# Second-layer expert tiles: the carried columns of a gathered row tile move to their own ring, and the row buffers reload on new conditions

A Trainium2 kernel in raw Bass, reviewed for correctness before it was run.

## The reference

~~~python
import numpy as np
import jax
import jax.numpy as jnp
def _softmax(x, axis=-1):
    return jax.nn.softmax(x, axis=axis)
def _gelu(x):
    return jax.nn.gelu(x, approximate=True)
def _silu(x):
    return jax.nn.silu(x)
def _sigmoid(x):
    return jax.nn.sigmoid(x)
def _layernorm(x, axis=-1, eps=1e-05):
    m = jnp.mean(x, axis=axis, keepdims=True)
    v = jnp.var(x, axis=axis, keepdims=True)
    return (x - m) / jnp.sqrt(v + eps)
def _scatter_add(tgt, idx, src, axis=0):
    return tgt.at[idx].add(src)
def _segment_sum(src, seg, n):
    return jax.ops.segment_sum(src, seg, n)
kernel_name = 'mk_xattn_ffn_d2_seqx_r8_43cfa1'
def setup_inputs(seed: int=0):
    np.random.seed(seed)
    _w = jnp.asarray
    def _rec_inputs():
        import jax
        import jax.numpy as jnp
        _rk = jax.random.key(seed)
        x = 0.0003765 + 1 * jax.random.normal(jax.random.fold_in(_rk, 1), (16, 128, 128), jnp.float32)
        _lenS = 128 - jax.random.randint(jax.random.fold_in(_rk, 7), (16,), 0, max(1, 128 // 4) + 1, jnp.int32)
        _lenS2 = 77 - jax.random.randint(jax.random.fold_in(_rk, 8), (16,), 0, max(1, 77 // 4) + 1, jnp.int32)
        _ctx_1024P = jax.random.normal(jax.random.fold_in(_rk, 11), (16, 16, 128), jnp.float32)
        _ctx_1024c = jax.random.dirichlet(jax.random.fold_in(_rk, 511), 0.3 * jnp.ones((16,), jnp.float32), (16, 77))
        _ctx_1024t = jnp.einsum('bsk,bkd->bsd', _ctx_1024c, _ctx_1024P)
        _ctx_1024t = _ctx_1024t * jax.lax.rsqrt(jnp.mean(jnp.square(_ctx_1024t)) + 1e-12) * 0.953939
        ctx_1024 = -0.000292821 + 1.00034 * (_ctx_1024t + 0.3 * jax.random.normal(jax.random.fold_in(_rk, 611), (16, 77, 128), jnp.float32))
        _validS = jnp.arange(128)[None, :] < _lenS[:, None]
        _validS2 = jnp.arange(77)[None, :] < _lenS2[:, None]
        _causal = jnp.tril(jnp.ones((128, 128), dtype=bool))
        mask_Bx1xSxS2_ik1 = jnp.where(jnp.broadcast_to(_validS2[:, None, None, :], (16, 1, 128, 77)), 1, 0).astype(jnp.int32)
        mask_1x1xSxS2_if1 = jnp.where(jnp.ones((1, 1, 128, 77), dtype=bool), 1, 0).astype(jnp.int32)
        return (x, ctx_1024, mask_Bx1xSxS2_ik1, mask_1x1xSxS2_if1)
    x, ctx_1024, mask_Bx1xSxS2_ik1, mask_1x1xSxS2_if1 = _rec_inputs()
    def _L0_xattn_setup():
        import jax, jax.numpy as jnp
        import numpy as np
        EMBED = 128
        HEADS = 16
        HEAD_DIM = EMBED // HEADS
        key = jax.random.key(seed)
        ks = jax.random.split(key, 6)
        N, S, E = (2, 256, EMBED)
        value = jax.random.normal(ks[0], (N, S, E), dtype=jnp.float32)
        k = jax.random.normal(ks[1], (N, S, E), dtype=jnp.float32)
        q = jax.random.normal(ks[2], (N, S, E), dtype=jnp.float32)
        mask = jax.random.randint(ks[3], (N, 1, S, S), 0, 2, dtype=jnp.int32)
        W_fc = jax.random.normal(ks[4], (E, E), dtype=jnp.float32) * (1.0 / np.sqrt(E))
        b_fc = jax.random.normal(ks[5], (E,), dtype=jnp.float32) * 0.01
        return {'value': value, 'key': k, 'query': q, 'mask': mask, 'W_fc': W_fc, 'b_fc': b_fc}
    _L0_xattn_all = _L0_xattn_setup()
    _L0_xattn_in = {k: v for k, v in _L0_xattn_all.items() if k in ('W_fc', 'b_fc')}
    del _L0_xattn_all
    def _L0_ffn_setup():
        import jax, jax.numpy as jnp
        import numpy as np
        B, T, D, H, E = (4, 256, 128, 256, 8)
        TOP_K = int(E * 0.25)
        key = jax.random.key(seed)
        ks = jax.random.split(key, 6)
        x = jax.random.normal(ks[0], (B, T, D), dtype=jnp.float32)
        gate = jax.random.normal(ks[1], (D, E), dtype=jnp.float32)
        W1 = jax.random.normal(ks[2], (E, D, H), dtype=jnp.float32) * D ** (-0.5)
        b1 = jnp.zeros((E, H), dtype=jnp.float32)
        W2 = jax.random.normal(ks[3], (E, H, D), dtype=jnp.float32) * H ** (-0.5)
        b2 = jnp.zeros((E, D), dtype=jnp.float32)
        return {'x': x, 'gate': gate, 'W1': W1, 'b1': b1, 'W2': W2, 'b2': b2}
    _L0_ffn_all = _L0_ffn_setup()
    _L0_ffn_in = {k: v for k, v in _L0_ffn_all.items() if k in ('gate', 'W1', 'b1', 'W2', 'b2')}
    del _L0_ffn_all
    def _L1_xattn_setup():
        import jax, jax.numpy as jnp
        import numpy as np
        import math
        H = 16
        D_MODEL = 128
        B, S = (2, 256)
        key = jax.random.key(seed)
        ks = jax.random.split(key, 7)
        q = jax.random.normal(ks[0], (B, S, D_MODEL), dtype=jnp.float32)
        k = jax.random.normal(ks[1], (B, S, D_MODEL), dtype=jnp.float32)
        v = jax.random.normal(ks[2], (B, S, D_MODEL), dtype=jnp.float32)
        mask = jnp.ones((1, 1, S, S), dtype=jnp.int32)
        sc = 1.0 / math.sqrt(D_MODEL)
        W_Q = jax.random.normal(ks[3], (D_MODEL, D_MODEL), dtype=jnp.float32) * sc
        W_K = jax.random.normal(ks[4], (D_MODEL, D_MODEL), dtype=jnp.float32) * sc
        W_V = jax.random.normal(ks[5], (D_MODEL, D_MODEL), dtype=jnp.float32) * sc
        W_T = jax.random.normal(ks[6], (D_MODEL, D_MODEL), dtype=jnp.float32) * sc
        return {'q': q, 'k': k, 'v': v, 'mask': mask, 'W_Q': W_Q, 'W_K': W_K, 'W_V': W_V, 'W_T': W_T}
    _L1_xattn_all = _L1_xattn_setup()
    _L1_xattn_in = {k: v for k, v in _L1_xattn_all.items() if k in ('W_Q', 'W_K', 'W_V', 'W_T')}
    del _L1_xattn_all
    def _L1_ffn_setup():
        import jax, jax.numpy as jnp
        import numpy as np
        NUM_EXPERTS = 8
        N_EMBD = 128
        D_FF = 4 * N_EMBD
        B, S = (4, 256)
        key = jax.random.key(seed)
        ks = jax.random.split(key, 6)
        x = jax.random.normal(ks[0], (B, S, N_EMBD), dtype=jnp.float32)
        gate_w = jax.random.normal(ks[1], (N_EMBD, NUM_EXPERTS), dtype=jnp.float32) * 0.02
        w1 = jax.random.normal(ks[2], (NUM_EXPERTS, N_EMBD, D_FF), dtype=jnp.float32) * 0.02
        b1 = jnp.zeros((NUM_EXPERTS, D_FF), dtype=jnp.float32)
        w2 = jax.random.normal(ks[3], (NUM_EXPERTS, D_FF, N_EMBD), dtype=jnp.float32) * 0.02
        b2 = jnp.zeros((NUM_EXPERTS, N_EMBD), dtype=jnp.float32)
        return {'x': x, 'gate_w': gate_w, 'w1': w1, 'b1': b1, 'w2': w2, 'b2': b2}
    _L1_ffn_all = _L1_ffn_setup()
    _L1_ffn_in = {k: v for k, v in _L1_ffn_all.items() if k in ('gate_w', 'w1', 'b1', 'w2', 'b2')}
    del _L1_ffn_all
    return {'x': x, 'ctx_1024': ctx_1024, 'mask_Bx1xSxS2_ik1': mask_Bx1xSxS2_ik1, 'mask_1x1xSxS2_if1': mask_1x1xSxS2_if1, 'L0_xattn_W_fc': _L0_xattn_in['W_fc'], 'L0_xattn_b_fc': _L0_xattn_in['b_fc'], 'L0_ffn_gate': _L0_ffn_in['gate'], 'L0_ffn_W1': _L0_ffn_in['W1'], 'L0_ffn_b1': _L0_ffn_in['b1'], 'L0_ffn_W2': _L0_ffn_in['W2'], 'L0_ffn_b2': _L0_ffn_in['b2'], 'L1_xattn_W_Q': _L1_xattn_in['W_Q'], 'L1_xattn_W_K': _L1_xattn_in['W_K'], 'L1_xattn_W_V': _L1_xattn_in['W_V'], 'L1_xattn_W_T': _L1_xattn_in['W_T'], 'L1_ffn_gate_w': _L1_ffn_in['gate_w'], 'L1_ffn_w1': _L1_ffn_in['w1'], 'L1_ffn_b1': _L1_ffn_in['b1'], 'L1_ffn_w2': _L1_ffn_in['w2'], 'L1_ffn_b2': _L1_ffn_in['b2']}
def reference(x, ctx_1024, mask_Bx1xSxS2_ik1, mask_1x1xSxS2_if1, L0_xattn_W_fc, L0_xattn_b_fc, L0_ffn_gate, L0_ffn_W1, L0_ffn_b1, L0_ffn_W2, L0_ffn_b2, L1_xattn_W_Q, L1_xattn_W_K, L1_xattn_W_V, L1_xattn_W_T, L1_ffn_gate_w, L1_ffn_w1, L1_ffn_b1, L1_ffn_w2, L1_ffn_b2):
    import jax
    import jax.numpy as jnp
    def _L0_xattn_ref(value, key, query, mask, W_fc, b_fc):
        import jax, jax.numpy as jnp
        import numpy as np
        EMBED = 128
        HEADS = 16
        HEAD_DIM = EMBED // HEADS
        N, Sq, E = query.shape
        Sk = key.shape[1]
        Sv = value.shape[1]
        v = value.reshape(N, Sv, HEADS, HEAD_DIM)
        k = key.reshape(N, Sk, HEADS, HEAD_DIM)
        q = query.reshape(N, Sq, HEADS, HEAD_DIM)
        energy = jnp.einsum('nqhd,nkhd->nhqk', q, k)
        energy = jnp.where(mask == 0, jnp.float32(-1e+20), energy)
        attention = jax.nn.softmax(energy / jnp.sqrt(jnp.float32(E)), axis=3)
        out = jnp.einsum('nhql,nlhd->nqhd', attention, v).reshape(N, Sq, E)
        out = out @ W_fc.T + b_fc
        return out
    def _L0_ffn_ref(x, gate, W1, b1, W2, b2):
        import jax, jax.numpy as jnp
        import numpy as np
        B, T, D, H, E = (4, 256, 128, 256, 8)
        TOP_K = int(E * 0.25)
        raw_gate = jax.nn.softmax(jnp.einsum('btd,de->bte', x, gate), axis=-1)
        topk_scores, topk_idx = jax.lax.top_k(raw_gate, TOP_K)
        mask = jax.nn.one_hot(topk_idx, E, dtype=raw_gate.dtype).sum(axis=-2)
        gate_topk = mask * raw_gate
        gate_topk = gate_topk / jnp.maximum(gate_topk.sum(axis=-1, keepdims=True), 1e-12)
        h = jax.nn.relu(jnp.einsum('btd,edh->beth', x, W1) + b1[None, :, None, :])
        expert_out = jnp.einsum('beth,ehd->betd', h, W2) + b2[None, :, None, :]
        out = jnp.einsum('bte,betd->btd', gate_topk, expert_out)
        return out
    def _L1_xattn_ref(q, k, v, mask, W_Q, W_K, W_V, W_T):
        import jax, jax.numpy as jnp
        import numpy as np
        import math
        H = 16
        D_MODEL = 128
        B, S = (2, 256)
        def split_heads(x):
            Bq, Sq, Dq = x.shape
            return x.reshape(Bq, Sq, H, Dq // H).transpose(0, 2, 1, 3)
        Q = split_heads(q @ W_Q)
        K = split_heads(k @ W_K)
        V = split_heads(v @ W_V)
        d_k = Q.shape[-1]
        score = jnp.einsum('bhqd,bhkd->bhqk', Q, K) / math.sqrt(d_k)
        score = jnp.where(mask == 0, jnp.float32(-1000000000.0), score)
        attn = jax.nn.softmax(score, axis=-1)
        out = jnp.einsum('bhqk,bhkd->bhqd', attn, V)
        out = out.transpose(0, 2, 1, 3).reshape(q.shape[0], q.shape[1], D_MODEL)
        return out @ W_T
    def _L1_ffn_ref(x, gate_w, w1, b1, w2, b2):
        import jax, jax.numpy as jnp
        import numpy as np
        NUM_EXPERTS = 8
        N_EMBD = 128
        D_FF = 4 * N_EMBD
        B, S = (4, 256)
        Bb, Ss, D = x.shape
        x_flat = x.reshape(-1, D)
        router_logits = x_flat @ gate_w
        router_probs = jax.nn.softmax(router_logits, axis=-1)
        expert_idx = jnp.argmax(router_probs, axis=-1)
        expert_w = jnp.take_along_axis(router_probs, expert_idx[:, None], axis=1)[:, 0]
        out = jnp.zeros_like(x_flat)
        for e in range(NUM_EXPERTS):
            h = jax.nn.gelu(x_flat @ w1[e] + b1[e], approximate=False)
            y = h @ w2[e] + b2[e]
            sel = expert_idx == e
            out = out + jnp.where(sel, expert_w, 0.0)[:, None] * y
        return out.reshape(Bb, Ss, D)
    x = x + _L0_xattn_ref(ctx_1024, ctx_1024, _layernorm(x, axis=-1), mask_Bx1xSxS2_ik1, L0_xattn_W_fc, L0_xattn_b_fc)
    x = x + _L0_ffn_ref(_layernorm(x, axis=-1), L0_ffn_gate, L0_ffn_W1, L0_ffn_b1, L0_ffn_W2, L0_ffn_b2)
    x = x + _L1_xattn_ref(_layernorm(x, axis=-1), ctx_1024, ctx_1024, mask_1x1xSxS2_if1, L1_xattn_W_Q, L1_xattn_W_K, L1_xattn_W_V, L1_xattn_W_T)
    x = x + _L1_ffn_ref(_layernorm(x, axis=-1), L1_ffn_gate_w, L1_ffn_w1, L1_ffn_b1, L1_ffn_w2, L1_ffn_b2)
    return x
_drawn_inputs = setup_inputs
def setup_inputs(seed=0):
    import zlib
    import numpy as np
    out = dict(_drawn_inputs(seed))
    spreads = {'L0_ffn_b1': (0.0, 0.1),
     'L0_ffn_b2': (0.0, 0.1),
     'L1_ffn_b1': (0.0, 0.8),
     'L1_ffn_b2': (0.0, 0.649)}
    factors = {'L1_ffn_gate_w': 4.217, 'L1_ffn_w1': 8.0, 'L1_ffn_w2': 8.0}
    for name, (base, spread) in spreads.items():
        noise = np.random.default_rng([zlib.crc32(name.encode()), seed]).standard_normal(out[name].shape)
        drawn = base * np.exp(spread * noise) if base else spread * noise
        out[name] = jnp.asarray(drawn.astype(out[name].dtype))
    for name, factor in factors.items():
        out[name] = (out[name] * factor).astype(out[name].dtype)
    return out
~~~

## The kernel before

This version passed the check below.

Parts that the change does not touch are left out, as marked.

~~~python
from contextlib import ExitStack
import concourse.bass as bass
from concourse import mybir
F32 = mybir.dt.float32
BF16 = mybir.dt.bfloat16
I32 = mybir.dt.int32
U32 = mybir.dt.uint32
ALU = mybir.AluOpType
ACT = mybir.ActivationFunctionType
AX_X = mybir.AxisListType.X
P = 128
NB = 16
D = 128
NH = 16
DH = D // NH
NK = 77
G = 4
J = NH // G
GK = J * NK
E = 8
QT = 4
REGION = NB * P + P
SPARE = E * REGION
MASKED = 1e20
EPS = 1e-5
FF = (256, 512)
TOPK = (2, 1)
TILES = tuple(NB * k + E - 1 for k in TOPK)
EBITS = E.bit_length() - 1
WORD = 6
NW = tuple(t // 4 + 2 for t in TILES)
ROW_LEN = (D, 2 * D + 2)
SCALE = (float(D) ** -0.5, float(DH) ** -0.5)
def wait(eng, sem, value):
    if not isinstance(value, int) or value > 0:
        eng.wait_ge(sem, value)
def here(b):
    return not isinstance(b, int) or 0 <= b < NB
def build(nc, x, ctx_in, mask0, mask1, wfc, bfc, gate0, w1_0, b1_0, w2_0, b2_0,
          wq, wk, wv, wt, gate1, w1_1, b1_1, w2_1, b2_1, out):
    xs = [nc.dram_tensor(f"sorted_rows{l}", (SPARE + P, ROW_LEN[l]), F32).ap() for l in range(2)]
    ys = nc.dram_tensor("sorted_outputs", (TILES[0] * P, D), F32).ap()
    out_rows = out.rearrange("b p d -> (b p) d")
    with ExitStack() as stack:
        def sb(name, shape, dt=F32):
            return stack.enter_context(nc.sbuf_tensor(name, shape, dt))
        def pb(name, shape, dt=F32):
            return stack.enter_context(nc.psum_tensor(name, shape, dt))
        def sem(name):
            return stack.enter_context(nc.semaphore(name))
        X = sb("X", [P, NB, D])
# ... lines 52 to 95 left out
        Q = sb("Q", [P, 2, G, P])
# ... lines 97 to 99 left out
        KB = sb("KB", [P, 2, GK])
        VP = sb("VP", [NK, 2, G, 160])
        M = sb("M", [P, 2, 2 * J])
        SB = sb("SB", [P, 2 * GK])
        PR = sb("PR", [P, 2, 2 * GK])
        PT = sb("PT", [NK, 2, NH * P])
        SUM = sb("SUM", [P, 2, NH])
        R = sb("R", [P, NH])
        RX = sb("RX", [P, D])
        RT = sb("RT", [P, P])
        OT = sb("OT", [P, 2, P])
        XR = sb("XR", [P, NB, ROW_LEN[1]])
        xg = sb("xg", [P, 2, D])
        xgT = sb("xgT", [P, 2, P])
        LG = sb("LG", [P, QT, E])
# ... lines 115 to 120 left out
        val = sb("val", [P, 2, QT])
        eq = sb("eq", [P, QT, E])
        rank = sb("rank", [P, QT, E])
        first = sb("first", [P, QT])
        OH = sb("OH", [P, 2, NB, E])
        prob2 = sb("prob2", [P, QT, E])
        gden = sb("gden", [P, QT])
        OHB = sb("OHB", [P, QT, E], BF16)
        ohsum = sb("ohsum", [P, E])
        OHacc = sb("OHacc", [P, E], BF16)
        pos = sb("pos", [P, QT, E])
        posk = sb("posk", [P, QT, E])
        POSF = sb("POSF", [P, 2, NB])
        IDX = [sb(f"IDX{l}", [P, 2, NB], I32) for l in range(2)]
        IDXG = sb("IDXG", [P, 2, NB], I32)
        GV = sb("GV", [P, 2, NB])
        cnt = sb("cnt", [P, E])
        cnti = sb("cnti", [P, E], I32)
        nti = sb("nti", [P, E], I32)
        ntf = sb("ntf", [P, E])
        cum = sb("cum", [P, 4, 4 + E])
        ge = sb("ge", [1, max(TILES), E - 1])
        gen = sb("gen", [1, max(TILES), E - 1])
        tef = sb("tef", [1, 4 * max(NW) + WORD - 1])
        packf = sb("packf", [1, max(NW)])
        startf = sb("startf", [1, max(TILES)])
        tel = sb("tel", [1, max(TILES)])
        validf = sb("validf", [1, max(TILES)])
        offf = sb("offf", [1, max(TILES)])
        rowf = sb("rowf", [1, max(TILES)])
        shift = sb("shift", [P, E])
        moved = sb("moved", [P, NB, E])
        movedr = sb("movedr", [P, NB])
        fillf = sb("fillf", [1, E])
        TE = [sb(f"TE{l}", [1, NW[l]], I32) for l in range(2)]
        ROW = [sb(f"ROW{l}", [1, TILES[l]], I32) for l in range(2)]
        FILL = [sb(f"FILL{l}", [1, E], I32) for l in range(2)]
        xt = sb("xt", [P, 4, ROW_LEN[1]])
        xtT = sb("xtT", [P, 2, P])
        H = sb("H", [P, 2, max(FF)])
        HT = sb("HT", [P, 2, max(FF)])
        Y = sb("Y", [P, 4, D])
        Ytok = sb("Ytok", [P, 4], I32)
        YG = sb("YG", [P, 4, 2, D])
        S = pb("S", [P, G, 512])
        PTp = pb("PTp", [P, 2, 512])
        A = pb("A", [P, 512])
        B = pb("B", [P, 512])
        names = ("w_ok proj_ld wfc_ld mask_ld bias_ld bias_split bias_parts pool_chain ident_ok consts_ok "
                 "a_full a_read b_full b_read bias_ok vp_ok "
                 "combined comb_part st1_ok mv1_ok ve1_ok rstd1_ok xn_ok "
                 "s_ok m_ok sub_ok sum_ok exp_ok pt_ok pt_used kb_ok recip_ok rx_ok pv_done "
                 "st2_ok mv2_ok ve2_ok rstd2_ok xn2_ok xg_ok r1 rexp_ok r2 r3  ohb_ok idx_ok tab tables_ok idxg_ok "
                 "scattered filled xtT_ok xtT_used h_ok h_used hT_ok hT_used y_ok y_used held q_zero fill_ok").split()
        s = {n: sem(n) for n in names}
        ctx_ld = [sem(f"ctx_ld{i}") for i in range(4)]
        x_ld = [sem(f"x_ld{i}") for i in range(2)]
        xt_ld = [sem(f"xt_ld{i}") for i in range(4)]
        y_st = [sem(f"y_st{i}") for i in range(4)]
        out_st = [sem(f"out_st{i}") for i in range(4)]
        gath = [sem(f"gath{i}") for i in range(4)]
        block = stack.enter_context(nc.Block())
        R1N, R2N, R3N, TABN = 2, (18, 9), (7, 4), (34, 24)
        W_ALL = 16 * 2 * (1 + E)
        FIRST, LAST = -3, NB + 4
        def over_batches(eng, l, body):
            for b in range(FIRST, 4):
                body(l, b, b % 4, b // 4)
            with eng.Fori(1, 3) as i:
                for k in range(4):
                    body(l, i * 4 + k, k, i)
            for b in range(NB - 4, LAST):
                body(l, b, b % 4, b // 4)
        def over_tiles(eng, l, body, lead, lag):
            n = TILES[l]
            top = (n - lead) // 4 * 4
            for r in range(-lead, 4):
                body(l, r, r % 4, r // 4)
            with eng.Fori(1, top // 4) as i:
                for k in range(4):
                    body(l, i * 4 + k, k, i)
            for r in range(top, n + lag):
                body(l, r, r % 4, r // 4)
        def tile_here(l, r):
            return not isinstance(r, int) or 0 <= r < TILES[l]
        def fill_up(eng, l, experts):
            for e in experts:
                row = eng.value_load(FILL[l][0:1, e:e + 1], min_val=0, max_val=SPARE)
                eng.dma_start(xs[l][bass.ds(row, P), :], zeros[:, 0:ROW_LEN[l]]).then_inc(s["filled"], 16)
        T0 = (0, TILES[0])
        SLOT0 = ([0] * 4, [len(range(k, TILES[0], 4)) for k in range(4)])
        def a_uses(l, b):
            return ((["xc"] if here(b + 2) else []) + (["qkv"] if l and (here(b + 2) or here(b + 1)) else [])
                    + (["gl"] if here(b) or here(b - 2) or here(b - 3) else []))
        def b_uses(l, b):
            return ((["pv", "proj"] if here(b - 1) else [])
# ... lines 217 to 236 left out
        def _(sp):
            xv = x.rearrange("b p d -> p b d")
            sp.dma_start(X[:, 0:4, :], xv[:, 0:4, :]).then_inc(x_ld[0], 16)
            def load_ctx(l, b, k):
                n = NB * l + b
                wait(sp, s["kb_ok"], n - 3)
                wait(sp, s["vp_ok"], n - 3)
                sp.dma_start(ctx[:, k, :], ctx_in[b, :, :]).then_inc(ctx_ld[k], 16)
            for b in range(4):
                load_ctx(0, b, b)
            sp.dma_start(wfc_sb[:, :], wfc).then_inc(s["wfc_ld"], 16)
            sp.dma_start(bfc_sb[:, :], bfc.rearrange("(a d) -> a d", a=1)).then_inc(s["wfc_ld"], 16)
            sp.dma_start(mask0_sb[:, :, :], mask0.rearrange("b o q k -> q (b o) k")).then_inc(s["mask_ld"], 16)
            sp.dma_start(mask1_sb[:, :], mask1.rearrange("a o q k -> q (a o k)")).then_inc(s["mask_ld"], 16)
            sp.dma_start(X[:, 4:NB, :], xv[:, 4:NB, :]).then_inc(x_ld[1], 16)
            for dst, src in ((gate[0], gate0), (gate[1], gate1), (wq_sb, wq), (wk_sb, wk), (wv_sb, wv), (wt_sb, wt)):
                sp.dma_start(dst[:, :], src).then_inc(s["proj_ld"], 16)
            for l, (b1, b2) in enumerate(((b1_0, b2_0), (b1_1, b2_1))):
                sp.dma_start(b1row[l][:, :], b1).then_inc(s["bias_ld"], 16)
                sp.dma_start(b2row[l][:, :], b2).then_inc(s["bias_ld"], 16)
            for l, (w1, w2) in enumerate(((w1_0, w2_0), (w1_1, w2_1))):
                sp.dma_start(W1[l][:, :].rearrange("p (e f) -> p e f", e=E),
                             w1.rearrange("e d f -> d e f")).then_inc(s["w_ok"], 16)
                for e in range(E):
                    sp.dma_start(W2[l][:, e * FF[l]:(e + 1) * FF[l]].rearrange("p (c d) -> p c d", d=D),
                                 w2[e, :, :].rearrange("(c p) d -> p c d", p=P)).then_inc(s["w_ok"], 16)
            for l in range(2):
                if l:
                    for b in range(4):
                        load_ctx(l, b, b)
                with sp.Fori(1, 4) as i:
                    for k in range(4):
                        load_ctx(l, i * 4 + k, k)
                if l == 0:
                    sp.wait_ge(s["bias_split"], 1)
                    for i in range(2):
                        for c in range(3):
                            sp.dma_start(b1s[i][c:c + 1, :].rearrange("p (e f) -> p e f", e=E),
                                         b1part[i][:, c, :]).then_inc(s["bias_parts"], 16)
                            sp.dma_start(b2s[i][c:c + 1, :].rearrange("p (e f) -> p e f", e=E),
                                         b2part[i][:, c, :]).then_inc(s["bias_parts"], 16)
                sp.wait_ge(s["consts_ok"], 1)
                sp.wait_ge(s["fill_ok"], l + 1)
                fill_up(sp, l, range(0, E, 2))
                sp.dma_start(xs[l][SPARE:SPARE + P, :], zeros[:, 0:ROW_LEN[l]]).then_inc(s["filled"], 16)
                sp.wait_ge(s["tables_ok"], l + 1)
                sp.wait_ge(s["filled"], 16 * (E + 1) * (l + 1))
                sp.wait_ge(s["scattered"], 16 * NB * (TOPK[0] + l * TOPK[1]))
                def tile(l, r, k, j):
                    m = T0[l] + r
                    if tile_here(l, r + 4):
                        if not isinstance(r, int) or r >= 0:
                            sp.wait_ge(s["y_used" if l else "xtT_ok"], m + 1)
                        row = sp.value_load(ROW[l][0:1, bass.ds(r + 4, 1)], min_val=0, max_val=SPARE)
                        sp.dma_start(xt[:, k, 0:ROW_LEN[l]], xs[l][bass.ds(row, P), :]).then_inc(xt_ld[k], 16)
                    if l == 0 and tile_here(l, r - 2):
                        sp.wait_ge(s["y_used"], m - 1)
                        sp.dma_start(ys[bass.ds((r - 2) * P, P), :], Y[:, (k - 2) % 4, :]).then_inc(y_st[(k - 2) % 4], 16)
                over_tiles(sp, l, tile, 4, 2)
            for k in range(4):
                sp.wait_ge(out_st[k], 16 * len(range(k, TILES[1], 4)))
        @block.gpsimd
        def _(pool):
            count = [0]
            def link(ins):
                count[0] += 1
                ins.then_inc(s["pool_chain"], 1)
                pool.wait_ge(s["pool_chain"], count[0])
            link(pool.memset(ones_f[:, :], 1.0))
            link(pool.memset(minus_half[:, :], -0.5))
            pool.affine_select(out=ident[:, :], in_=ones_f[:, :], compare_op=ALU.is_equal, fill=0.0, base=0,
                               pattern=[[-1, P]], channel_multiplier=1).then_inc(s["ident_ok"], 1)
            pool.wait_ge(s["ident_ok"], 1)
            link(pool.tensor_copy(identb[:, :], ident[:, :]))
            for g in range(G):
                rows = slice(32 * g, 32 * g + 32)
                link(pool.affine_select(out=own_a[rows, :], in_=ones_f[rows, 0:J], compare_op=ALU.is_ge, fill=0.0,
                                        base=0, pattern=[[-DH, J]], channel_multiplier=1))
                link(pool.affine_select(out=own[rows, :], in_=own_a[rows, :], compare_op=ALU.is_ge, fill=0.0,
                                        base=DH - 1, pattern=[[DH, J]], channel_multiplier=-1))
            pool.memset(Q[:, :, :, :], 0.0).then_inc(s["q_zero"], 1)
            link(pool.memset(VP[:, :, :, :], 0.0))
            def constants():
                link(pool.memset(zeros[:, :], 0.0))
                link(pool.iota(zeros[:, 2 * D + 1:2 * D + 2].bitcast(I32), pattern=[[0, 1]], base=NB * P, channel_multiplier=1))
                link(pool.iota(XR[:, :, 2 * D + 1].bitcast(I32), pattern=[[P, NB]], base=0, channel_multiplier=1))
                link(pool.memset(OHacc[:, :], 0.0))
                link(pool.memset(cum[:, :, :], 0.0))
                link(pool.memset(tef[:, :], 0.0))
                link(pool.tensor_copy(onesb[:, :], ones_f[:, :]))
                link(pool.affine_select(out=before[:, :], in_=onesb[:, :], compare_op=ALU.is_gt, fill=0.0, base=0,
                                        pattern=[[1, P]], channel_multiplier=-1))
                link(pool.iota(iot[:, :, :], pattern=[[0, QT], [REGION, E]], base=0, channel_multiplier=0))
                link(pool.tensor_copy(region0[:, :, :], iot[:, :, :]))
                link(pool.iota(iot[:, :, :], pattern=[[0, QT], [-1, E]], base=E, channel_multiplier=0))
# ... lines 332 to 344 left out
            def rstd(n, k, mv, ve, rs, mv_ok, ve_ok, rs_ok):
                pool.wait_ge(s[mv_ok], n + 1)
                pool.tensor_scalar(ve[:, k:k + 1], mv[:, k, 1:2], EPS, None, ALU.add).then_inc(s[ve_ok], 1)
                pool.wait_ge(s[ve_ok], n + 1)
                pool.tensor_tensor(rs[:, k:k + 1], ve[:, k:k + 1], minus_half[:, :], ALU.pow).then_inc(s[rs_ok], 1)
            def body(l, b):
                n, p = NB * l + b, b % 2
                if here(b):
                    if l:
                        pool.wait_ge(s["a_read"], a_turn(l, b - 1, (b - 1) % 4, (b - 1) // 4, "qkv"))
                    else:
                        pool.wait_ge(ctx_ld[b % 4], 16 * (b // 4 + 1))
                    wait(pool, s["pv_done"], n - 1)
                    values = Vs[:, p, :] if l else ctx[:, b % 4, :]
                    for g in range(G):
# ... lines 360 to 362 left out
                if here(b - 2):
                    t, k = b - 2, (b - 2) % 4
                    pool.wait_ge(s["rstd2_ok"], n - 1)
                    pool.tensor_scalar(XR[:, t, 0:D], XR[:, t, D:2 * D] if l else X[:, t, :], mv2[:, k, 0:1], rstd2[:, k:k + 1],
                                       ALU.subtract, ALU.mult).then_inc(s["xn2_ok"], 1)
                if here(b - 1):
                    wait(pool, s["xg_ok"], n - 4)
                    rstd(n - 1, (b - 1) % 4, mv2, ve2, rstd2, "mv2_ok", "ve2_ok", "rstd2_ok")
                if here(b + 3):
                    wait(pool, s["xn_ok"], n)
                    rstd(n + 3, (b + 3) % 4, mv1, ve1, rstd1, "mv1_ok", "ve1_ok", "rstd1_ok")
                if here(b - 8):
# ... lines 375 to 377 left out
                    for k in range(TOPK[l]):
                        pool.indirect_dma_start(
                            out=xs[l], out_offset=bass.IndirectOffsetOnAxis(ap=IDX[l][:, k, t:t + 1].bitcast(U32), axis=0),
                            in_=XR[:, t, 0:ROW_LEN[l]], in_offset=None).then_inc(s["scattered"], 16)
            def gather(l, t):
                wait(pool, s["combined"], NB * l + t - 3)
                for k in range(TOPK[l]):
                    pool.indirect_dma_start(
# ... lines 386 to 388 left out
            for l in range(2):
# ... lines 390 to 400 left out
                if l == 0:
                    pool.wait_ge(s["idxg_ok"], 1)
                    for k in range(4):
                        pool.wait_ge(y_st[k], 16 * SLOT0[1][k])
            for r in range(TILES[1]):
                pool.wait_ge(s["y_used"], T0[1] + r + 1)
                pool.indirect_dma_start(
                    out=out_rows, out_offset=bass.IndirectOffsetOnAxis(ap=Ytok[:, r % 4:r % 4 + 1].bitcast(U32), axis=0),
                    in_=Y[:, r % 4, :], in_offset=None, bounds_check=NB * P - 1, oob_is_err=False).then_inc(out_st[r % 4], 16)
        @block.scalar
        def _(act):
            def exps(n, p, h):
                wait(act, s["pt_ok"], 4 * n + 2 * h - 2)
                if h:
                    act.wait_ge(s["sub_ok"], n + 1)
                    wait(act, s["sum_ok"], n)
                    last = act.activation(PR[:, 1, :], SB[:, :], ACT.Exp, scale=-1.0)
                else:
                    act.wait_ge(s["m_ok"], 2 * n + 1)
                    wait(act, s["recip_ok"], n - 1)
                    for j in range(2 * J):
                        last = act.activation(PR[:, 0, j * NK:(j + 1) * NK], S[:, j // J, j % J * NK:(j % J + 1) * NK],
                                              ACT.Exp, bias=M[:, 0, j:j + 1], scale=-1.0, accum_out=SUM[:, p, j:j + 1])
                last.then_inc(s["exp_ok"], 1)
            def probs_out(n, p, h):
                wait(act, s["pv_done"], n - 1)
                for q in range(2):
                    wait(act, s["pt_ok"], 4 * n + 2 * h + q + 1)
                    at = (2 * h + q) * J * P
                    act.copy(PT[:, p, at:at + J * P], PTp[0:NK, q, :]).then_inc(s["pt_used"], 1)
            def queries(l, p):
                for g in range(G):
                    rows = slice(32 * g, 32 * g + 32)
                    act.activation(Q[rows, p, g, :], A[rows, 0:P], ACT.Copy, scale=-SCALE[l])
            def body(l, b, k, q):
# ... lines 436 to 439 left out
                if here(b + 2):
                    act.wait_ge(s["a_full"], a_turn(*at, "xc"))
                    wait(act, s["s_ok"], 2 * n + 2)
                    if l:
                        act.copy(xT[:, p, :], A[:, 0:P])
# ... lines 445 to 447 left out
                if l and (here(b + 2) or here(b + 1)):
# ... lines 449 to 452 left out
                    if here(b + 1):
                        wait(act, s["vp_ok"], n)
                        ins = act.copy(Vs[:, 1 - p, :], A[0:NK, 2 * P:3 * P])
                    ins.then_inc(s["a_read"], 1)
# ... lines 457 to 460 left out
                if here(b) or here(b - 2) or here(b - 3):
                    act.wait_ge(s["a_full"], a_turn(*at, "gl"))
                    if here(b):
                        wait(act, s["pv_done"], n)
                        ins = act.copy(RT[:, :], A[:, 2 * P:3 * P])
                    if here(b - 2):
# ... lines 467 to 470 left out
                if k == 2 and here(b - 6):
                    act.wait_ge(s["r1"], 2 * (4 * l + q - 1) + 2)
                    act.activation(rexp[:, :, :], rsub[:, :, :], ACT.Exp).then_inc(s["rexp_ok"], 1)
            act.wait_ge(s["q_zero"], 1)
            act.wait_ge(s["a_full"], 1)
            act.copy(wfcT[:, :], A[:, 0:P]).then_inc(s["a_read"], 1)
            for l in range(2):
                over_batches(act, l, body)
                act.wait_ge(s["consts_ok"], 1)
                act.wait_ge(s["fill_ok"], l + 1)
                fill_up(act, l, range(1, E, 2))
                def tile(l, r, k, j):
                    m = T0[l] + r
                    if tile_here(l, r + 1):
                        act.wait_ge(s["h_ok"], m + 2)
                        wait(act, s["hT_ok"], m)
                        act.activation(H[:, (k + 1) % 2, 0:FF[l]], S[:, (k + 1) % 2, 0:FF[l]],
                                       ACT.Gelu if l else ACT.Relu).then_inc(s["h_used"], 1)
                    if tile_here(l, r + 2):
                        act.wait_ge(s["xtT_ok"], m + 3)
                        wait(act, s["h_ok"], m + 1)
                        act.copy(xtT[:, k % 2, :], A[:, 0:P]).then_inc(s["xtT_used"], 1)
                over_tiles(act, l, tile, 2, 0)
        @block.tensor
        def _(pe):
            mm = pe.matmul
            def scores(l, b, k, q, h):
                n, p = NB * l + b, k % 2
                pe.wait_ge(s["kb_ok"], n + 1)
                pe.wait_ge(s["bias_ok"], 1)
                wait(pe, s["sub_ok" if h else "exp_ok"], n if h else 2 * n - 1)
                mask = bias1[:, None, :] if l else bias[:, bass.ds(b, 1), :]
                for g in (2 * h, 2 * h + 1):
# ... lines 504 to 508 left out
            def probs_t(n, h):
                pe.wait_ge(s["exp_ok"], 2 * n + h + 1)
                for q in range(2):
                    wait(pe, s["pt_used"], 4 * n + 2 * h + q - 1)
                    for j in range(J):
                        at = (q * J + j) * NK
                        t = pe.transpose(PTp[0:NK, q, j * P:(j + 1) * P], PR[:, h, at:at + NK], ident[:, :])
                    t.then_inc(s["pt_ok"], 1)
            def fill(full, read, t):
                wait(pe, s[read], t - 1)
            def body(l, b, k, q):
                n, p, at = NB * l + b, k % 2, (l, b, k, q)
# ... lines 521 to 584 left out
            for l in range(2):
# ... lines 586 to 596 left out
                def tile(l, r, k, j):
# ... lines 598 to 600 left out
                    if tile_here(l, r + 1):
                        e = expert(word[0], k, 2)
                        pe.wait_ge(s["xtT_used"], m + 2)
                        wait(pe, s["h_used"], m)
                        h = S[:, (k + 1) % 2, 0:FF[l]]
                        mm(h, onesb[0:3, :], b1s[l][:, bass.ds(e * FF[l], FF[l])], start=True, stop=False)
                        mm(h, xtT[:, (k + 1) % 2, :], W1[l][:, bass.ds(e * FF[l], FF[l])],
                           start=False, stop=True).then_inc(s["h_ok"], 1)
                    if tile_here(l, r + 2):
                        kk = (k + 2) % 4
                        pe.wait_ge(xt_ld[kk], (j + (k + 2) // 4 + SLOT0[l][kk] + 1) * 16)
                        wait(pe, s["xtT_used"], m + 2)
                        pe.transpose(A[:, 0:P], xt[:, kk, 0:D], ident[:, :]).then_inc(s["xtT_ok"], 1)
                    if tile_here(l, r):
                        pe.wait_ge(s["h_used"], m + 1)
                        wait(pe, s["hT_used"], m - 1)
                        for c in range(nf):
                            v = pe.transpose(S[:, 2 + k % 2, c * P:(c + 1) * P], H[:, k % 2, c * P:(c + 1) * P], ident[:, :])
                        v.then_inc(s["hT_ok"], 1)
                    if tile_here(l, r - 1):
                        e = expert(word[0], k, 0)
                        pe.wait_ge(s["hT_used"], m)
                        wait(pe, s["y_used"], m - 2)
                        y = PTp[:, (k + 1) % 2, 0:D]
                        mm(y, onesb[0:3, :], b2s[l][:, bass.ds(e * D, D)], start=True, stop=False)
                        for c in range(nf):
                            v = mm(y, HT[:, (k + 1) % 2, c * P:(c + 1) * P], W2[l][:, bass.ds(e * FF[l] + c * P, D)],
                                   start=False, stop=(c == nf - 1))
                        v.then_inc(s["y_ok"], 1)
                over_tiles(pe, l, tile, 2, 1)
                done = T0[l] + TILES[l]
# ... lines 632 to 634 left out
        def _(dve):
# ... lines 636 to 638 left out
            def maximum(n, h):
                dve.wait_ge(s["s_ok"], 2 * n + h + 1)
                if h:
                    wait(dve, s["exp_ok"], 2 * n)
                m = M[:, h, :].rearrange("p (g j) -> p g j", g=2)
                dve.tensor_reduce(m, halves(h), AX_X, ALU.min).then_inc(s["m_ok"], 1)
# ... lines 645 to 648 left out
            def recip(n, p):
                dve.wait_ge(s["exp_ok"], 2 * n + 2)
                dve.tensor_reduce(SUM[:, p, 2 * J:NH], PR[:, 1, :].rearrange("p (j k) -> p j k", k=NK),
                                  AX_X, ALU.add).then_inc(s["sum_ok"], 1)
                dve.wait_ge(s["sum_ok"], n + 1)
                dve.reciprocal(R[:, :], SUM[:, p, :]).then_inc(s["recip_ok"], 1)
                dve.wait_ge(s["recip_ok"], n + 1)
                ts(RX[:, :].rearrange("p (h d) -> p h d", d=DH), R[:, :, None].to_broadcast([P, NH, DH]),
                   1.0, None, ALU.mult).then_inc(s["rx_ok"], 1)
            def hold():
                dve.sem_inc(s["held"], 1)
# ... lines 660 to 665 left out
            def combine(l, b, k, q):
                dve.wait_ge(gath[k], (TOPK[l] * (q + 1) + l * TOPK[0] * 4) * 16)
                for c in range(TOPK[l]):
# ... lines 669 to 671 left out
                    dve.scalar_tensor_tensor(out=X[:, b, :], in0=YG[:, k, c, :], scalar=GV[:, c, bass.ds(b, 1)],
                                             in1=X[:, b, :], op0=ALU.mult, op1=ALU.add)\
                        .then_inc(s["combined" if lastc else "comb_part"], 1)
            def chain(name, base):
                count = [0]
# ... lines 677 to 688 left out
            def route2(l, quad, t0, part):
# ... lines 690 to 714 left out
                if part == 2 and TOPK[l] == 2:
                    chosen(1)
                    tt(OHB[:, :, :], oh(0), oh(1), ALU.add).then_inc(s["ohb_ok"], 1)
                    link(tt(gden[:, :], val[:, 0, :], val[:, 1, :], ALU.add))
                    link(ts(gden[:, :], gden[:, :], 1e-12, None, ALU.max))
                    link(dve.reciprocal(gden[:, :], gden[:, :]))
                    link(tt(GV[:, :, bass.ds(t0, QT)], val[:, :, :], gden[:, None, :].to_broadcast([P, 2, QT]), ALU.mult))
                if part == 2 and TOPK[l] == 1:
                    ts(OHB[:, :, :], oh(0), 1.0, None, ALU.mult).then_inc(s["ohb_ok"], 1)
                    link(ts(XR[:, bass.ds(t0, QT), 2 * D], val[:, 0, :], 1.0, None, ALU.mult))
                assert start + c[0] == stop, c
            def route3(l, quad, t0, turn_no):
                link, c = chain("r3", quad * R3N[0] if l == 0 else (quad - 4) * R3N[1] + 4 * R3N[0])
                dve.wait_ge(s["b_full"], turn_no)
                tt(pos[:, :, :], B[:, 0:QT * E].rearrange("p (t e) -> p t e", t=QT), region0[:, :, :],
                   ALU.add).then_inc(s["b_read"], 1)
                dve.wait_ge(s["b_read"], turn_no)
                for k in range(TOPK[l]):
# ... lines 733 to 743 left out
            def keys(n, p, l, t):
                dve.wait_ge(s["a_read"], t)
                wait(dve, s["s_ok"], 2 * n + 2)
                src = kTs if l else cT
                tt(KB[:, p, :].rearrange("p (j k) -> p j k", j=J), src[:, p, None, :].to_broadcast([P, J, NK]),
                   own[:, :, None].to_broadcast([P, J, NK]), ALU.mult).then_inc(s["kb_ok"], 1)
            def row(t):
                return X[:, bass.ds(t, 1), :].rearrange("p a d -> p (a d)")
            def attended(l, t):
                return XR[:, bass.ds(t, 1), D:2 * D].rearrange("p a d -> p (a d)") if l else row(t)
            def body(l, b, k, q):
# ... lines 755 to 759 left out
                if here(b + 2):
                    kk = (k + 2) % 4
                    dve.wait_ge(s["rstd1_ok"], n + 3)
                    ts(xn[:, p, :], row(b + 2), mv1[:, kk, 0:1], rstd1[:, kk:kk + 1],
                       ALU.subtract, ALU.mult).then_inc(s["xn_ok"], 1)
                if here(b - 1):
                    dve.wait_ge(s["b_full"], b_turn(*at, "pv"))
                    dve.wait_ge(s["a_read"], a_turn(l, b - 1, (k - 1) % 4, q - (k == 0), "gl"))
                    tt(OT[:, 1 - p, :], B[:, 0:P], RT[:, :], ALU.mult).then_inc(s["b_read"], 1)
                    dve.sem_inc(s["pv_done"], 1)
                if here(b):
                    recip(n, p)
                if here(b - 2):
# ... lines 773 to 776 left out
                    ts(xg[:, p, :], attended(l, b - 2), mv2[:, kk, 0:1], rstd2[:, kk:kk + 1],
                       ALU.subtract, ALU.mult).then_inc(s["xg_ok"], 1)
                if k == 3 and here(b - 7):
                    route2(l, 4 * l + q - 1, (q - 1) * QT, 1)
# ... lines 781 to 788 left out
                if here(b - 1):
                    dve.wait_ge(s["b_full"], b_turn(*at, "proj"))
                    xb = attended(l, b - 1)
                    tt(xb, B[:, 0:D], row(b - 1), ALU.add).then_inc(s["b_read"], 1)
                    dve.wait_ge(s["b_read"], b_turn(*at, "proj"))
                    wait(dve, s["xn2_ok"], n - 4)
                    stats(xb, n - 1, 1 - p, (k - 1) % 4, st2, mv2, "st2_ok", "mv2_ok")
                if here(b + 3):
# ... lines 797 to 810 left out
            def tables(l):
# ... lines 812 to 815 left out
                dve.wait_ge(s["b_full"], counts_turn(l))
                cp(cnt[:, :], B[:, 0:E]).then_inc(s["b_read"], 1)
                dve.wait_ge(s["b_read"], counts_turn(l))
                link(tt(fillf[:, :], cnt[0:1, :], region0[0:1, 0, :], ALU.add))
                cp(FILL[l][:, :], fillf[:, :]).then_inc(s["fill_ok"], 1)
                link(ts(cnti[:, :], cnt[:, :], float(P - 1), None, ALU.add))
                link(ts(nti[:, :], cnti[:, :], 7, None, ALU.arith_shift_right))
# ... lines 823 to 833 left out
                link(tt(offf[:, 0:nt], tile_no[:, 0:nt, 0], startf[:, 0:nt], ALU.subtract))
                link(dve.scalar_tensor_tensor(out=offf[:, 0:nt], in0=offf[:, 0:nt], scalar=float(P), in1=validf[:, 0:nt],
                                              op0=ALU.mult, op1=ALU.mult))
                link(tt(tel[:, 0:nt], tef[:, WORD - 1:WORD - 1 + nt], validf[:, 0:nt], ALU.subtract))
                link(dve.scalar_tensor_tensor(out=rowf[:, 0:nt], in0=tel[:, 0:nt], scalar=float(REGION), in1=offf[:, 0:nt],
                                              op0=ALU.mult, op1=ALU.add))
                ts(ROW[l][:, :], rowf[:, 0:nt], float(REGION), None, ALU.add)
                nw = NW[l]
                link(cp(packf[:, 0:nw], experts(WORD - 1, nw)))
                for i in range(WORD - 2, -1, -1):
                    link(dve.scalar_tensor_tensor(out=packf[:, 0:nw], in0=packf[:, 0:nw], scalar=float(E),
                                                  in1=experts(i, nw), op0=ALU.mult, op1=ALU.add))
                cp(TE[l][:, :], packf[:, 0:nw]).then_inc(s["tables_ok"], 1)
                link(dve.memset(OHacc[:, :], 0.0))
                if l == 0:
                    link(tt(shift[:, :], cum[:, 3, 4:], ntf[:, :], ALU.subtract))
                    link(dve.scalar_tensor_tensor(out=shift[:, :], in0=shift[:, :], scalar=float(P), in1=region0[:, 0, :],
                                                  op0=ALU.mult, op1=ALU.subtract))
                    for k in range(TOPK[0]):
                        link(tt(moved[:, :, :], OH[:, k, :, :], shift[:, None, :].to_broadcast([P, NB, E]), ALU.mult))
                        link(dve.tensor_reduce(movedr[:, :], moved[:, :, :], AX_X, ALU.add))
                        link(tt(movedr[:, :], movedr[:, :], POSF[:, k, :], ALU.add))
                        link(cp(IDXG[:, k, :], movedr[:, :]))
                    dve.sem_inc(s["idxg_ok"], 1)
                assert c[0] == TABN[l], c
            dve.wait_ge(s["mask_ld"], 32)
            ts(bias1[:, :], mask1_sb[:, :], 0.0, MASKED, ALU.is_equal, ALU.mult)
            ts(bias[:, :, :], mask0_sb[:, :, :], 0.0, MASKED, ALU.is_equal, ALU.mult).then_inc(s["bias_ok"], 1)
            for l in range(2):
                over_batches(dve, l, body)
                tables(l)
                def tile(l, r, k, j):
                    m = T0[l] + r
                    if tile_here(l, r):
                        dve.wait_ge(s["hT_ok"], m + 1)
                        wait(dve, s["y_ok"], m - 1)
                        cp(HT[:, k % 2, 0:FF[l]], S[:, 2 + k % 2, 0:FF[l]]).then_inc(s["hT_used"], 1)
                    if tile_here(l, r - 1):
                        kk = (k - 1) % 4
                        dve.wait_ge(s["y_ok"], m)
                        wait(dve, out_st[kk] if l else y_st[kk], (j + (k - 1) // 4) * 16)
                        if l:
                            cp(Ytok[:, kk:kk + 1], xt[:, kk, 2 * D + 1:].bitcast(I32))
                            dve.scalar_tensor_tensor(out=Y[:, kk, :], in0=PTp[:, kk % 2, 0:D], scalar=xt[:, kk, 2 * D:2 * D + 1],
                                                     in1=xt[:, kk, D:2 * D], op0=ALU.mult, op1=ALU.add)\
                                .then_inc(s["y_used"], 1)
                        else:
                            cp(Y[:, kk, :], PTp[:, kk % 2, 0:D]).then_inc(s["y_used"], 1)
                over_tiles(dve, l, tile, 2, 1)
_INS = ['x', 'ctx_1024', 'mask_Bx1xSxS2_ik1', 'mask_1x1xSxS2_if1', 'L0_xattn_W_fc', 'L0_xattn_b_fc', 'L0_ffn_gate',
        'L0_ffn_W1', 'L0_ffn_b1', 'L0_ffn_W2', 'L0_ffn_b2', 'L1_xattn_W_Q', 'L1_xattn_W_K', 'L1_xattn_W_V',
        'L1_xattn_W_T', 'L1_ffn_gate_w', 'L1_ffn_w1', 'L1_ffn_b1', 'L1_ffn_w2', 'L1_ffn_b2']
def kernel(**inputs):
    import numpy as _np
    import concourse.bacc as _bacc
    from concourse import mybir as _mybir
    from concourse.bass_utils import run_bass_kernel_spmd as _run
    nc = _bacc.Bacc("TRN2", target_bir_lowering=False, num_devices=1)
    arrays, args = {}, []
    for name in _INS:
        a = _np.ascontiguousarray(inputs[name])
        arrays[f"in_{name}_dram"] = a
        args.append(nc.dram_tensor(f"in_{name}_dram", a.shape, _mybir.dt.from_np(a.dtype), kind="ExternalInput").ap())
    args.append(nc.dram_tensor("out_dram", (16, 128, 128), _mybir.dt.float32, kind="ExternalOutput").ap())
    build(nc, *args)
    r = _run(nc, [arrays], core_ids=[0])
    return r.results[0]["out_dram"]
~~~

## The change

In layer 1 each sorted row carries the normed input, the residual, the gate probability and the token number, and a slot of `xt` stayed occupied until the tile's output was formed. The change lets VectorE copy columns `D:` into a four-slot buffer `carried` as soon as the load lands. SyncE can then refill the `xt` slot once the transpose (`xtT_ok`) and the copy (`carried_ok`) are done, about three tiles earlier than with `y_used`. The final combine and the token number are read from `carried`.

~~~diff
--- before.py
+++ after.py
@@ -159,8 +159,9 @@
         xtT = sb("xtT", [P, 2, P])
         H = sb("H", [P, 2, max(FF)])
         HT = sb("HT", [P, 2, max(FF)])
         Y = sb("Y", [P, 4, D])
+        carried = sb("carried", [P, 4, ROW_LEN[1] - D])
         Ytok = sb("Ytok", [P, 4], I32)
         YG = sb("YG", [P, 4, 2, D])
         S = pb("S", [P, G, 512])
         PTp = pb("PTp", [P, 2, 512])
@@ -170,9 +171,9 @@
                  "a_full a_read b_full b_read bias_ok vp_ok "
                  "combined comb_part st1_ok mv1_ok ve1_ok rstd1_ok xn_ok "
                  "s_ok m_ok sub_ok sum_ok exp_ok pt_ok pt_used kb_ok recip_ok rx_ok pv_done "
                  "st2_ok mv2_ok ve2_ok rstd2_ok xn2_ok xg_ok r1 rexp_ok r2 r3  ohb_ok idx_ok tab tables_ok idxg_ok "
-                 "scattered filled xtT_ok xtT_used h_ok h_used hT_ok hT_used y_ok y_used held q_zero fill_ok").split()
+                 "scattered filled xtT_ok xtT_used h_ok h_used hT_ok hT_used y_ok y_used held q_zero fill_ok carried_ok").split()
         s = {n: sem(n) for n in names}
         ctx_ld = [sem(f"ctx_ld{i}") for i in range(4)]
         x_ld = [sem(f"x_ld{i}") for i in range(2)]
         xt_ld = [sem(f"xt_ld{i}") for i in range(4)]
@@ -284,10 +285,11 @@
                 sp.wait_ge(s["scattered"], 16 * NB * (TOPK[0] + l * TOPK[1]))
                 def tile(l, r, k, j):
                     m = T0[l] + r
                     if tile_here(l, r + 4):
-                        if not isinstance(r, int) or r >= 0:
-                            sp.wait_ge(s["y_used" if l else "xtT_ok"], m + 1)
+                        wait(sp, s["xtT_ok"], m + 1)
+                        if l and (not isinstance(r, int) or r >= 0):
+                            sp.wait_ge(s["carried_ok"], r + 1)
                         row = sp.value_load(ROW[l][0:1, bass.ds(r + 4, 1)], min_val=0, max_val=SPARE)
                         sp.dma_start(xt[:, k, 0:ROW_LEN[l]], xs[l][bass.ds(row, P), :]).then_inc(xt_ld[k], 16)
                     if l == 0 and tile_here(l, r - 2):
                         sp.wait_ge(s["y_used"], m - 1)
@@ -872,14 +874,18 @@
                         kk = (k - 1) % 4
                         dve.wait_ge(s["y_ok"], m)
                         wait(dve, out_st[kk] if l else y_st[kk], (j + (k - 1) // 4) * 16)
                         if l:
-                            cp(Ytok[:, kk:kk + 1], xt[:, kk, 2 * D + 1:].bitcast(I32))
-                            dve.scalar_tensor_tensor(out=Y[:, kk, :], in0=PTp[:, kk % 2, 0:D], scalar=xt[:, kk, 2 * D:2 * D + 1],
-                                                     in1=xt[:, kk, D:2 * D], op0=ALU.mult, op1=ALU.add)\
+                            cp(Ytok[:, kk:kk + 1], carried[:, kk, D + 1:].bitcast(I32))
+                            dve.scalar_tensor_tensor(out=Y[:, kk, :], in0=PTp[:, kk % 2, 0:D], scalar=carried[:, kk, D:D + 1],
+                                                     in1=carried[:, kk, 0:D], op0=ALU.mult, op1=ALU.add)\
                                 .then_inc(s["y_used"], 1)
                         else:
                             cp(Y[:, kk, :], PTp[:, kk % 2, 0:D]).then_inc(s["y_used"], 1)
+                    if l and tile_here(l, r + 2):
+                        kk = (k + 2) % 4
+                        dve.wait_ge(xt_ld[kk], (j + (k + 2) // 4 + SLOT0[l][kk] + 1) * 16)
+                        cp(carried[:, kk, :], xt[:, kk, D:]).then_inc(s["carried_ok"], 1)
                 over_tiles(dve, l, tile, 2, 1)
 _INS = ['x', 'ctx_1024', 'mask_Bx1xSxS2_ik1', 'mask_1x1xSxS2_if1', 'L0_xattn_W_fc', 'L0_xattn_b_fc', 'L0_ffn_gate',
         'L0_ffn_W1', 'L0_ffn_b1', 'L0_ffn_W2', 'L0_ffn_b2', 'L1_xattn_W_Q', 'L1_xattn_W_K', 'L1_xattn_W_V',
         'L1_xattn_W_T', 'L1_ffn_gate_w', 'L1_ffn_w1', 'L1_ffn_b1', 'L1_ffn_w2', 'L1_ffn_b2']
~~~

## The check

The check is the build for the chip, then a run in the instruction-level simulator with its race detector on. The run must end, and the outputs must be finite and agree with the reference within bounds. The ways it can end:

A. it passes
B. a data race: two accesses to the same memory (SBUF, PSUM or DRAM) that nothing orders, a PSUM bank conflict among them
C. a semaphore race: a wait that different increments can meet, or an increment or clear that is not ordered with a wait and can change what the wait sees
D. deadlock or hang: instructions wait on each other for ever, whether the build finds the cycle, the simulator stops, or the run times out
E. NaN or inf turns up in an output or on the way
F. wrong values: finite, but they differ from the reference by more than the check allows
G. a read of memory that was never written or still holds another tile's data, or an access out of bounds
H. the build refuses the kernel: no space, an operand or instruction that the hardware rules do not allow, or a check of the builder such as low-precision accumulation
I. the chip stops the program with an error

## The review, before the run

Constants: `TILES` is (39, 23), `ROW_LEN[1]` is 258, and `carried` is [128, 4, 130].

**`xt` slots (SyncE DMA writes; TensorE and VectorE read).** TensorE reads columns `0:D` and signals `xtT_ok`. VectorE reads `D:` and increments `carried_ok` on the copy itself. The refill for tile r+4 waits for `xtT_ok >= m+1` and `carried_ok >= r+1`, so both readers of tile r are done. Layer 0 has only the TensorE reader, and `wait` skips values at or below zero, so its behaviour is unchanged.

For layer 1 with r = -4..-1 the waits are 36..39, which layer 0's 39 transposes meet. The wait for 36 alone would not cover tile 36 in slot 0. The earlier `sp.wait_ge(s["tables_ok"], l + 1)` does, because layer 0's tiles finish long before those tables.

**Counts.** VectorE runs r = -2..3, then 4..19 in the loop, then 20..23. Tile r+2 therefore covers 0..22 once each, giving 23 increments. SyncE's largest waits come at r = 18: `carried_ok` 19 and `xtT_ok` 58 of 62.

The `xt_ld` wait at r = -2 has k = 2, j = -1, kk = 0, and equals (-1+1+10+1)*16 = 176. That is the eleventh load of slot 0. The formula matches TensorE's. Only one load per slot is in flight, and the next one follows both consumers' waits, so no other increment can meet them.

**`carried` read after write, same engine.** The Trainium skill's VectorE page says that the DRAIN after each instruction does not make a same-engine read after write safe, and VectorE never waits on `carried_ok`. A round trip supplies the order:
- The copy of tile t is issued in trip t-2, before the `HT` copy of tile t in trip t.
- That `HT` copy increments `hT_used`, and TensorE waits on it before forming y for t.
- VectorE waits on `y_ok` for tile t in trip t+1, before reading `carried`.

This holds for tile 0: copy at -2, `HT` at 0, read at 1. A later increment already stands for an earlier instruction of the same engine in the passing kernel, as with the `Ytok` copy ahead of `y_used`.

**`carried` write after read, same engine.** The combine of tile t reads slot t%4 in trip t+1, and tile t+4's copy overwrites it in trip t+2. No semaphore round trip covers this pair: `y_ok` for tile t+1 only implies `y_used` through tile t-1. The order is VectorE's program order, with four instructions between the combine and the overwrite. An in-order engine reads before the later write, so this should be accepted. It deserves the least trust.

**Deadlock.** In trip r TensorE passes its own `xt_ld` wait for tile r+2 before the transpose that raises `hT_ok` for r. VectorE's new wait comes after `hT_ok`, so it adds no dependency for r >= 0. At r = -2 and -1 it needs only initial loads, which depend on finished tables, fills and scatters. SyncE's load of r+4 needs VectorE trip r-2, so there is no cycle.

**Layout and token bits.** `carried` 0:D is the residual, column D the probability and D+1 the token, matching old columns D:2D, 2D and 2D+1. The token is an integer moved by an fp32 copy, so it is a subnormal (at most 2175 as bits). Flushing would send rows to token 0. The skill's DVE scalar-operand page treats subnormals as usable in the fp32 adder, and a same-dtype copy does no arithmetic, so the bits should survive. The later int32 copy is unchanged.

**Uninitialised reads.** Layer 1 loads write all 258 columns, and the new copy is guarded by `if l`.

**Space and rules.** The buffer costs 2080 bytes per partition. The visible buffers, with W1 and W2 counted as fp32 because SyncE loads them without a cast, come to roughly 137 KB; the hidden ones plausibly add 45 KB. That is below the usable 208 KiB. Semaphores rise to 85. The combine still has one PSUM input.

**`Y`, `Ytok`, `PTp`.** Their `out_st`, `y_used` and `y_ok` guards are unchanged.

Chances: A 80, B 9, C 1, D 2, E 1, F 3, G 1, H 2, I 1.
Forecast: A

## The result

The version failed with a data race.

~~~text
RaceCondition: Single-core race (core 0)
WRITE(carried) without proper synchronization with prior op READ(carried) which is DVE instruction #856, but this WRITE is only synchronized with DVE instructions through #855.
Prior Instruction I-9074 : DVE TensorCopy wait:S[y_ok]>=40 out=[dt.int32@Ytok_set:[[4, 128], [1, 1]]] in=[dt.int32@carried_set+129:[[520, 128], [1, 1]]] 
Current Instruction I-9085 : DVE TensorCopy wait:S[xt_ld0]>=192 out=[dt.float32@carried_set:[[520, 128], [1, 130]]] in=[dt.float32@xt_set+128:[[1032, 128], [1, 130]]]  update:S[carried_ok]++1
~~~

## The repair

A later version passed the same check. Against the failing version:

~~~diff
--- before.py
+++ after.py
@@ -878,18 +878,19 @@
                             cp(Ytok[:, kk:kk + 1], carried[:, kk, D + 1:].bitcast(I32))
                             dve.scalar_tensor_tensor(out=Y[:, kk, :], in0=PTp[:, kk % 2, 0:D], scalar=carried[:, kk, D:D + 1],
                                                      in1=carried[:, kk, 0:D], op0=ALU.mult, op1=ALU.add)\
                                 .then_inc(s["y_used"], 1)
                         else:
                             cp(Y[:, kk, :], PTp[:, kk % 2, 0:D]).then_inc(s["y_used"], 1)
                     if l and tile_here(l, r + 2):
                         kk = (k + 2) % 4
                         dve.wait_ge(xt_ld[kk], (j + (k + 2) // 4 + SLOT0[l][kk] + 1) * 16)
+                        dve.wait_ge(s["y_used"], m - 1)
                         cp(carried[:, kk, :], xt[:, kk, D:]).then_inc(s["carried_ok"], 1)
                 over_tiles(dve, l, tile, 2, 1)
 _INS = ['x', 'ctx_1024', 'mask_Bx1xSxS2_ik1', 'mask_1x1xSxS2_if1', 'L0_xattn_W_fc', 'L0_xattn_b_fc', 'L0_ffn_gate',
         'L0_ffn_W1', 'L0_ffn_b1', 'L0_ffn_W2', 'L0_ffn_b2', 'L1_xattn_W_Q', 'L1_xattn_W_K', 'L1_xattn_W_V',
         'L1_xattn_W_T', 'L1_ffn_gate_w', 'L1_ffn_w1', 'L1_ffn_b1', 'L1_ffn_w2', 'L1_ffn_b2']
 def kernel(**inputs):
     import numpy as _np
     import concourse.bacc as _bacc
     from concourse import mybir as _mybir
~~~

## Why

The fault is a write after read on one engine, in the new buffer `carried`. The overwriting line is `cp(carried[:, kk, :], xt[:, kk, D:]).then_inc(s["carried_ok"], 1)`. The earlier readers are the `Ytok` copy and the combine one trip before. All three run on VectorE, and no wait ahead of the copy shows that those readers have completed.

**Placing the two instructions.**
- The prior instruction waits for `y_ok>=40`. That wait is `m` with m = 39 + r, so r = 1 and the tile is r-1 = 0. Its input `carried_set+129` is slot 0, column D+1, the token.
- The current instruction waits for `xt_ld0` 192. With j = 0 and k = 2 the formula gives (0+1+10+1)*16 = 192, so r = 2 and the tile is r+2 = 4. Tile 4 also uses slot 0.
- The copies of tiles 0 to 3 fill fresh slots in trips -2 to 1. Tile 4's copy is therefore the first to overwrite a slot that has been read.

**What the write is ordered after.** VectorE issues in this order:
- Trip 1: the `HT` copy of tile 1, the `Ytok` copy of tile 0, the combine of tile 0, the copy of tile 3.
- Trip 2: the `HT` copy of tile 2, the `Ytok` copy of tile 1, the combine of tile 1, the copy of tile 4.

The waits passed by then reach back as follows:
- `y_ok` 41 means TensorE formed y for tile 1. Before that it waited for `hT_used` 41, the `HT` copy of tile 1. Its `y_used` wait is m-2 = 39, which layer 0 alone meets.
- `hT_ok` 42 comes from TensorE's trip 2, after y for tile 0, and reaches no further.
- `xt_ld0` 192 is tile 4's load. SyncE issued it at r = 0 after `xtT_ok` 40 and `carried_ok` 1, and the latter is the copy from trip -2.

The latest VectorE instruction known to be complete is thus the `HT` copy of tile 1. It stands directly before the `Ytok` copy of tile 0, which agrees with "through #855" and the read being #856. The combine of tile 0 reads the same slot just after and is equally uncovered. The tool names only the first pair.

In the version before, these columns lay in `xt`. The overwriter was a DMA that waited for `y_used`. The change moved the readers to `carried` and made VectorE the overwriter, but the `carried_ok` 1 that the load of tile 4 waited for says that the copy of tile 0 out of `xt` is complete, and nothing about the readers of `carried`.

**The repair.** It is one line: `dve.wait_ge(s["y_used"], m - 1)` before the copy. In trip r the copy overwrites the slot of tile r-2, whose combine brings `y_used` to 39 + (r-2) + 1 = m - 1. At r = 2 that is 40, exactly the combine of tile 0. The `Ytok` copy precedes that combine on the same engine, and the increment covers it for the checker, since the later version passes.

The awaited combine is issued in trip r-1, earlier on the same engine, so the wait cannot deadlock. It is a cure in the checker's terms: it waits for the completion of the real readers and hides nothing. The diff has no unrelated lines.

The passing run also shows that, in the simulator, the other new parts hold as written: the SyncE waits, the counts, the layout and the token bits carried by an fp32 copy. The read after write of `carried` holds there too: for tiles 0, 1, 21 and 22 through the `HT` round trip, and for the tiles between them the new `y_used` wait orders it as well.

## On a chip

Probably little harm on a chip, but nothing shown settles it. The Trainium skill's TensorE page calls VectorE's queue strict FIFO, and by the code four VectorE instructions stand between the combine and the overwrite, so an overtaking write is unlikely. The same-engine hazard that the skill's VectorE page measured is read after write without a semaphore; it reports no case of a later write overtaking an earlier read.

## The review in hindsight

The review found the overwrite and the trip that reads (it named the combine, the tool the `Ytok` copy just ahead of it), said "No semaphore round trip covers this pair" and called it the place that deserves the least trust. The step that went wrong was the next one: "An in-order engine reads before the later write, so this should be accepted." It took program order as enough for the checker without a line of code to support that, and left B at 9.

Its own count, "`y_ok` for tile t+1 only implies `y_used` through tile t-1", already showed that `y_ok` does not order the pair. Two things in the code spoke against trusting program order. This kernel makes VectorE wait on its own increments elsewhere, as in `dve.wait_ge(s["recip_ok"], n + 1)` after the reciprocal and `dve.wait_ge(s["b_read"], turn_no)` in `route3`. Both stand behind a write, so they bear on write after read indirectly. The removed SyncE wait on `y_used` had also been the guard for exactly these readers, and nothing on the new overwriter replaced it.

The review demanded a completion for the read after write and excused the write after read on the same engine. Its remaining findings agree with the passing run of the repaired version.

## What to carry to other kernels

When a ring buffer's writer and readers sit on one engine, check write after read as strictly as read after write: here the checker refused a VectorE write whose earlier read on the same engine was ordered by program order alone. For each overwrite, work out the last compute instruction of that engine whose completion the passed waits imply, and see whether the reader lies at or before it; this does not cover a DMA issued from the engine's queue. When a change moves data to a new buffer, carry the old buffer's release wait over to the new overwriter, with its count worked out again for the new place: here `m + 1` became `m - 1`.
